# A change to a kernel

A Trainium2 kernel in Tile. Each change is traced through the code before it is run; then its result is given, and at the end why.

## The inputs

The reference program's inputs, by name, type and shape:

~~~text
x: float32 [16, 128, 1024]
ctx_4096: float32 [16, 128, 1024]
L0_xattn_Wq: float32 [1024, 1024]
L0_xattn_bq: float32 [1024]
L0_xattn_Wk: float32 [1024, 256]
L0_xattn_bk: float32 [256]
L0_xattn_Wv: float32 [1024, 256]
L0_xattn_bv: float32 [256]
L0_xattn_Wo: float32 [1024, 1024]
L0_xattn_bo: float32 [1024]
L0_ffn_kernel: bool [1024, 1024]
L0_ffn_scale: float32 []
~~~

## The kernel

This version passes the check below.

~~~python
import math
from contextlib import ExitStack
import concourse.bass as bass
import concourse.tile as tile
from concourse import mybir
from concourse.masks import make_identity
from concourse._compat import with_exitstack
FP = mybir.dt.float32
FR = mybir.dt.float32r
U8 = mybir.dt.uint8
AF = mybir.ActivationFunctionType
ALU = mybir.AluOpType
AX = mybir.AxisListType
PSUM = bass.MemoryType.PSUM
P = 128
EPS = 1e-5
FRACTION_EXC = 0.8
class Stream:
    def __init__(self):
        self.queue, self.events, self.now, self.n = [], [], 0.0, 0
    def add(self, *gens):
        self.queue.extend(gens)
    def later(self, us, fn):
        self.n += 1
        self.events.append((self.now + us, self.n, fn))
    def fire(self):
        event = min(self.events)
        self.events.remove(event)
        self.now += event[2]() or 0.0
    def piece(self):
        while self.queue:
            try:
                self.now += next(self.queue[0])
                return True
            except StopIteration:
                self.queue.pop(0)
        return False
    def run(self, until, keep=lambda: False):
        while self.now < until or keep():
            while self.events and min(self.events)[0] <= self.now:
                self.fire()
            if not self.piece():
                if not self.events:
                    return
                self.fire()
    def drain(self):
        while self.queue or self.events:
            self.run(self.now + 1.0)
def mixed(dense, light, skip=0, every=1):
    for n, us in enumerate(dense):
        yield us
        if n >= skip and (n - skip) % every == 0:
            yield next(light, 0.0)
    yield from light
def once(fn, *args):
    fn(*args)
    yield 0.0
@with_exitstack
def kernel_body(
    ctx: ExitStack,
    tc: tile.TileContext,
    x: bass.AP,
    key_value: bass.AP,
    Wq: bass.AP,
    bq: bass.AP,
    Wk: bass.AP,
    bk: bass.AP,
    Wv: bass.AP,
    bv: bass.AP,
    Wo: bass.AP,
    bo: bass.AP,
    ffn_w: bass.AP,
    ffn_scale: bass.AP,
    out: bass.AP,
):
    nc = tc.nc
    B, S, D = x.shape
    KV = Wk.shape[1]
    F = ffn_w.shape[1]
    HD = 32
    NG = D // KV
    NI = P // HD
    NA = KV // P
    NC = D // P
    XB = 3
    GB = 2
    T = GB * S
    HALF = 512
    assert S == P and F == D and NG == NI and NC == NA * NG
    n_exc = round(D * FRACTION_EXC)
    w_inh = -FRACTION_EXC / (1.0 - FRACTION_EXC)
    scale = 1.0 / math.sqrt(HD)
    const = ctx.enter_context(tc.tile_pool(name="const", bufs=1))
    dram = ctx.enter_context(tc.tile_pool(name="dram", bufs=1, space=bass.MemoryType.DRAM))
    work = ctx.enter_context(tc.tile_pool(name="work", bufs=1))
    small = ctx.enter_context(tc.tile_pool(name="small", bufs=4))
    ps_mm = ctx.enter_context(tc.tile_pool(name="ps_mm", bufs=2, space=PSUM))
    ps_tp = ctx.enter_context(tc.tile_pool(name="ps_tp", bufs=2, space=PSUM))
    ps_sc = ctx.enter_context(tc.tile_pool(name="ps_sc", bufs=4, space=PSUM))
    ident = const.tile([P, P], FP, name="ident")
    make_identity(nc, ident)
    minus_half = const.tile([P, 1], FP, name="minus_half")
    nc.gpsimd.memset(minus_half, -0.5)
    wk_sb = const.tile([P, NC, KV], FP, name="wk_sb")
    wv_sb = const.tile([P, NC, KV], FP, name="wv_sb")
    wf_sb = const.tile([P, NC, F], FR, name="wf_sb")
    bqT = const.tile([P, NA, NG], FP, name="bqT")
    bkT = const.tile([P, NA], FP, name="bkT")
    bv_b = const.tile([P, KV], FP, name="bv_b")
    bo_b = const.tile([P, D], FP, name="bo_b")
    fscale = const.tile([P, 1], FP, name="fscale")
    xs, xns, cs = {}, {}, {}
    def load_ctx(b):
        c_t = work.tile([P, D], FP, tag="ctx", name=f"ctx{b}", bufs=2)
        nc.sync.dma_start(out=c_t, in_=key_value[b])
        cs[b] = c_t
    def load_x(b):
        x_t = work.tile([P, D], FP, tag="xn", name=f"xn{b}", bufs=3)
        nc.sync.dma_start(out=x_t, in_=x[b])
        xns[b] = x_t
    def load_residual(b):
        x_t = work.tile([P, D], FP, tag="x", name=f"x{b}", bufs=XB)
        nc.sync.dma_start(out=x_t, in_=x[b])
        xs[b] = x_t
        for k in range(4):
            cut = slice(k * D // 4, (k + 1) * D // 4)
            stream.later(
                6.0 + 4.0 * k,
                lambda cut=cut: nc.gpsimd.tensor_add(x_t[:, cut], x_t[:, cut], bo_b[:, cut]) and None,
            )
    load_ctx(0)
    nc.sync.dma_start(out=wv_sb, in_=Wv.rearrange("(c p) n -> p c n", p=P))
    load_ctx(1)
    nc.sync.dma_start(out=wk_sb, in_=Wk.rearrange("(c p) n -> p c n", p=P))
    load_x(0)
    load_x(1)
    nc.gpsimd.dma_start(out=bkT, in_=bk)
    nc.gpsimd.dma_start(out=bv_b, in_=bv.partition_broadcast(P))
    nc.gpsimd.dma_start(out=bqT, in_=bq.rearrange("p (a g) -> p a g", a=NA))
    nc.gpsimd.dma_start(out=bo_b, in_=bo.partition_broadcast(P))
    nc.gpsimd.dma_start(out=fscale, in_=ffn_scale.partition_broadcast(P))
    bqs = const.tile([P, NA, NG], FP, name="bqs")
    PIECE = 1024
    RING = 8
    feed, pieces = [], []
    def want(src):
        feed.append(src)
        return len(feed) - 1
    def fetch():
        n = len(pieces)
        if n < len(feed):
            t = work.tile([P, PIECE], FP, tag="piece", name=f"piece{n}", bufs=RING)
            src = feed[n]()
            nc.sync.dma_start(out=t.rearrange("p (c n) -> p c n", c=src.shape[1]), in_=src)
            pieces.append(t)
    def q_block(r, o, k):
        src = Wq.rearrange("(r c p) n -> r p c n", r=2, p=P)[r]
        at = o * HALF + k * HALF // 2
        return src[:, :, at : at + HALF // 2]
    def o_block(r, o, k):
        src = Wo.rearrange("(r k c p) n -> r k p c n", r=2, k=2, p=P)[r, k]
        return src[:, :, o * HALF : (o + 1) * HALF]
    sums = {
        (w, n, k): dram.tile([P, PIECE], FP, name=f"{w}_{n}_{k}")
        for w in "qo"
        for n in range(1, 5)
        for k in range(2)
    }
    def want_sum(w, n, k):
        c = 4 if w == "q" else 2
        return want(lambda: sums[w, n, k].rearrange("p (c n) -> p c n", c=c))
    raws = []
    def load_ffn():
        fw = ffn_w.rearrange("(c p) n -> p c n", p=P)
        for h in range(2):
            raw = work.tile([P, NC // 2, F], U8, tag="x", name=f"raw{h}", bufs=XB)
            nc.sync.dma_start(out=raw, in_=fw[:, h * NC // 2 : (h + 1) * NC // 2])
            raws.append(raw)
    def convert_ffn():
        row_w = const.tile([P, 1], FP, name="row_w")
        nc.gpsimd.memset(row_w, 1.0)
        nc.gpsimd.affine_select(
            out=row_w,
            in_=row_w,
            compare_op=ALU.is_ge,
            fill=w_inh,
            base=n_exc % P - 1,
            pattern=[[0, 1]],
            channel_multiplier=-1,
        )
        for c in range(NC):
            raw = raws[c // (NC // 2)][:, c % (NC // 2)]
            if (c + 1) * P <= n_exc:
                nc.gpsimd.tensor_copy(wf_sb[:, c], raw)
            elif c * P >= n_exc:
                nc.vector.tensor_scalar_mul(wf_sb[:, c], raw, w_inh)
            else:
                nc.vector.tensor_scalar_mul(wf_sb[:, c], raw, row_w)
    def half_stats(stats, src, k):
        nc.vector.bn_stats(stats[:, k], src[:, k * HALF : (k + 1) * HALF])
    def normalize(dst, src, stats, name):
        mv = small.tile([P, 2], FP, tag="mv", name=f"mv_{name}")
        nc.vector.bn_aggr(mv, stats)
        ve = small.tile([P, 1], FP, tag="ve", name=f"ve_{name}")
        nc.vector.tensor_scalar_add(ve, mv[:, 1:2], EPS)
        rstd = small.tile([P, 1], FP, tag="rstd", name=f"rs_{name}")
        nc.gpsimd.tensor_tensor(rstd, ve, minus_half, ALU.pow)
        nc.vector.tensor_scalar(dst, src, mv[:, 0:1], rstd, ALU.subtract, ALU.mult)
    def new_stats(name):
        return small.tile([P, D // HALF, 6], FP, tag="stats", name=f"st_{name}")
    def accumulate(mm, pairs):
        n = len(pairs)
        for k, (lhsT, rhs) in enumerate(pairs):
            nc.tensor.matmul(mm, lhsT=lhsT, rhs=rhs, start=k == 0, stop=k == n - 1)
            if k % 2 == 1 and k < n - 1:
                yield 2 * rhs.shape[-1] / 600
    cTs, xTs, kTs, vs, qTs = {}, {}, {}, {}, {}
    HC = NC // 2
    def turned(store, srcs, grp, h, name, batches=range(GB)):
        if (grp, h) not in store:
            store[grp, h] = work.tile([P, HC, T], FP, tag="tT", name=f"{name}T{grp}_{h}", bufs=3)
        for j in batches:
            b = grp * GB + j
            src = srcs.pop(b) if h == 1 else srcs[b]
            tp = ps_tp.tile([P, HC, P], FP, tag="tp", name=f"tp_{name}{b}_{h}")
            for c in range(HC):
                at = (h * HC + c) * P
                nc.tensor.transpose(tp[:, c], src[:, at : at + P], ident)
            nc.scalar.copy(store[grp, h][:, :, j * S : (j + 1) * S], tp)
            yield 0.45
    def prep_ctx(grp, batches=range(GB)):
        for h in range(2):
            yield from turned(cTs, cs, grp, h, "c", batches)
    def prep_x(grp, h):
        yield from turned(xTs, xns, grp, h, "x")
    def chunk(store, grp, c):
        return store[grp, c // HC][:, c % HC]
    def norm_x(b):
        stats = new_stats(f"a{b}")
        for k in range(D // HALF):
            half_stats(stats, xns[b], k)
        normalize(xns[b], xns[b], stats, f"a{b}")
    def prep_k(grp):
        kT = work.tile([P, NA, T], FP, tag="kT", name=f"kT{grp}", bufs=2)
        kTs[grp] = kT
        for a in range(NA):
            mm = ps_mm.tile([P, T], FP, tag="mm", name=f"k_{grp}_{a}")
            yield from accumulate(
                mm, [(wk_sb[:, c, a * P : (a + 1) * P], chunk(cTs, grp, c)) for c in range(NC)]
            )
            nc.scalar.activation(kT[:, a], mm, AF.Identity, bias=bkT[:, a : a + 1])
            yield 0.85
    def prep_v(grp, batches=range(GB)):
        for j in batches:
            b = grp * GB + j
            v = work.tile([P, KV], FP, tag="v", name=f"v{b}", bufs=4)
            mm = ps_mm.tile([P, KV], FP, tag="mm", name=f"v_{b}")
            yield from accumulate(
                mm, [(chunk(cTs, grp, c)[:, j * S : (j + 1) * S], wv_sb[:, c]) for c in range(NC)]
            )
            nc.vector.tensor_add(v, mm, bv_b)
            vs[b] = v
            yield 0.85
    S4 = [P, NG, S]
    ADD, SUB, MULT = ALU.add, ALU.subtract, ALU.mult
    def prep_q_plain(a, at):
        for j in range(GB):
            qTs[j, a] = work.tile(S4, FP, tag="qT", name=f"qT{j}_{a}", bufs=6)
        for g in range(NG):
            mm = ps_mm.tile([P, GB, S], FP, tag="mm", name=f"q_{a}_{g}")
            k, cols = g // 2, slice(g % 2 * P, (g % 2 + 1) * P)
            yield from accumulate(
                mm,
                [
                    (
                        pieces[at[c // HC, k]].rearrange("p (c n) -> p c n", c=HC)[:, c % HC, cols],
                        chunk(xTs, 0, c),
                    )
                    for c in range(NC)
                ],
            )
            nc.scalar.activation(
                qTs[0, a][:, g], mm[:, 0], AF.Identity, bias=bqs[:, a, g : g + 1], scale=scale
            )
            nc.vector.tensor_scalar(
                qTs[1, a][:, g], mm[:, 1], scale, bqs[:, a, g : g + 1], MULT, ADD
            )
            yield 0.85
    def product(mm, pairs, start):
        for n, (part, some) in enumerate(pairs):
            for k, (lhsT, rhs) in enumerate(some):
                nc.tensor.matmul(
                    mm if part is None else mm[:, part],
                    lhsT=lhsT,
                    rhs=rhs,
                    start=start and n == k == 0,
                    stop=k == len(some) - 1,
                    skip_group_check=True,
                )
                if k % 2 == 1:
                    yield 2 * rhs.shape[-1] / 600
    def seven(name, product_of, read):
        u = ps_mm.tile([P, HALF], FP, tag="mm", name=f"{name}_u")
        yield from product_of("a11 b11", u, True)
        read(u, "c11")
        mm = ps_mm.tile([P, HALF], FP, tag="mm", name=f"{name}_c")
        yield from product_of("a12 b21", mm, True)
        read(mm, "c11")
        yield from product_of("s2 t2", u, False)
        read(u, "c12")
        mm = ps_mm.tile([P, HALF], FP, tag="mm", name=f"{name}_v")
        yield from product_of("s1 t1", mm, True)
        read(mm, "c22")
        yield from product_of("s3 t3", u, False)
        read(u, "c22")
        yield from product_of("s4 b22", mm, False)
        read(mm, "c12")
        yield from product_of("a22 t4", u, False)
        read(u, "c21")
    PRODUCTS = ["a11 b11", "a12 b21", "s2 t2", "s1 t1", "s3 t3", "s4 b22", "a22 t4"]
    def prep_q(grp):
        blocks = {"a11": (0, 0), "a12": (1, 0), "a22": (1, 1)}
        ids = {}
        for prod in PRODUCTS:
            left = prod.split()[0]
            for k in range(2):
                if left in blocks:
                    r, o = blocks[left]
                    ids[prod, k] = want(lambda r=r, o=o, k=k: q_block(r, o, k))
                else:
                    ids[prod, k] = want_sum("q", int(left[1]), k)
        def run():
            half = {}
            for h in range(2):
                for j in range(GB):
                    half[f"b{h + 1}{j + 1}"] = xTs[grp, h][:, :, j * S : (j + 1) * S]
            t = {n: work.tile(S4, FP, tag="comb", name=f"t{n}_{grp}", bufs=4) for n in range(1, 5)}
            def sum_(n, left, right):
                right = t[right] if right in t else half[right]
                nc.vector.tensor_tensor(t[n], half[left], right, SUB)
                half[f"t{n}"] = t[n]
            for us, *args in (
                (1.0, 1, "b12", "b11"),
                (2.5, 2, "b22", 1),
                (7.0, 3, "b22", "b12"),
                (9.5, 4, "b21", 2),
            ):
                stream.later(us, lambda args=args: sum_(*args))
            b0 = grp * GB
            out = {
                f"c{o + 1}{j + 1}": work.tile(S4, FP, tag="qT", name=f"qT{b0 + j}_{o}", bufs=6)
                for o in range(NA)
                for j in range(GB)
            }
            for o in range(NA):
                for j in range(GB):
                    qTs[b0 + j, o] = out[f"c{o + 1}{j + 1}"]
            written = set()
            def product_of(prod, mm, start):
                rhs = half[prod.split()[1]]
                mm = mm.rearrange("p (g n) -> p g n", g=NG)
                for k in range(2):
                    w = pieces[ids[prod, k]].rearrange("p (c n) -> p c n", c=HC)
                    yield from product(
                        mm,
                        [
                            (
                                2 * k + g,
                                [(w[:, c, g * P : (g + 1) * P], rhs[:, c]) for c in range(HC)],
                            )
                            for g in range(2)
                        ],
                        start and k == 0,
                    )
                    fetch()
            def read(mm, c):
                mm = mm.rearrange("p (g n) -> p g n", g=NG)
                if c in written:
                    other = out[c]
                else:
                    other = bqs[:, int(c[1]) - 1].unsqueeze(2).to_broadcast(S4)
                written.add(c)
                nc.vector.scalar_tensor_tensor(out[c], mm, scale, other, MULT, ADD)
            yield from seven(f"q{grp}", product_of, read)
        return run()
    yTs = {}
    def scores(b, a):
        grp, cols = b // GB, slice(b % GB * S, (b % GB + 1) * S)
        qT, kT = qTs[b, a], kTs[grp]
        tiles = [ps_sc.tile([P, NG, S], FP, tag="sc", name=f"sc_{b}_{a}_{i}") for i in range(NI)]
        for g in range(NG):
            for i in range(NI):
                rows = slice(i * HD, (i + 1) * HD)
                nc.tensor.matmul(
                    tiles[i][:, g],
                    lhsT=qT[rows, g],
                    rhs=kT[rows, a, cols],
                    start=True,
                    stop=True,
                )
        return tiles
    def exponentials(b, a, i, tile_):
        n = f"{b}_{a}_{i}"
        negm = small.tile([P, NG], FP, tag="negm", name=f"negm_{n}")
        nc.vector.tensor_reduce(negm, tile_, AX.X, ALU.max, negate=True)
        p = work.tile([P, NG, S], FP, tag="p", name=f"p_{n}", bufs=4)
        total = small.tile([P, NG], FP, tag="total", name=f"total_{n}")
        for g in range(NG):
            nc.scalar.activation(
                p[:, g],
                tile_[:, g],
                AF.Exp,
                bias=negm[:, g : g + 1],
                accum_out=total[:, g : g + 1],
            )
        return p, total
    def divide(b, a, i, p, total):
        inv = small.tile([P, NG], FP, tag="inv", name=f"inv_{b}_{a}_{i}")
        nc.vector.reciprocal(inv, total)
        nc.vector.tensor_mul(p, p, inv.unsqueeze(2).to_broadcast([P, NG, S]))
    def turn(b, a, i, p):
        tp = ps_tp.tile([P, NG, S], FP, tag="tp", name=f"tpp_{b}_{a}_{i}")
        for g in range(NG):
            nc.tensor.transpose(tp[:, g], p[:, g], ident)
        pt = work.tile([P, NG, S], FP, tag="pt", name=f"pt_{b}_{a}_{i}", bufs=4)
        nc.scalar.copy(pt, tp)
        return pt
    def weighted(b, a, pts):
        mm = ps_tp.tile([P, NG, S], FP, tag="tp", name=f"av_{b}_{a}")
        for i in range(NI):
            h = a * NI + i
            nc.tensor.matmul(
                mm[i * HD : (i + 1) * HD],
                lhsT=vs[b][:, h * HD : (h + 1) * HD],
                rhs=pts[i],
                start=True,
                stop=True,
            )
        yTs[b, a] = work.tile(S4, FP, tag="yT", name=f"yT{b}_{a}", bufs=7)
        nc.scalar.copy(yTs[b, a], mm)
    x2Ts, x2ns, x2stats = {}, {}, {}
    def out_proj(grp):
        blocks = {"b11": (0, 0), "b21": (1, 0), "b22": (1, 1)}
        ids = {}
        for prod in PRODUCTS:
            right = prod.split()[1]
            for k in range(2):
                if right in blocks:
                    r, o = blocks[right]
                    ids[prod, k] = want(lambda r=r, o=o, k=k: o_block(r, o, k))
                else:
                    ids[prod, k] = want_sum("o", int(right[1]), k)
        def run():
            b0 = grp * GB
            half = {f"a{j + 1}{a + 1}": yTs.pop((b0 + j, a)) for j in range(GB) for a in range(NA)}
            s = {n: work.tile(S4, FP, tag="comb", name=f"s{n}_{grp}", bufs=4) for n in range(1, 5)}
            def sum_(n, left, right, op):
                left = s[left] if left in s else half[left]
                right = s[right] if right in s else half[right]
                nc.vector.tensor_tensor(s[n], left, right, op)
                half[f"s{n}"] = s[n]
            for us, *args in (
                (1.0, 1, "a22", "a21", ADD),
                (2.5, 2, 1, "a11", SUB),
                (7.0, 3, "a11", "a21", SUB),
                (9.5, 4, "a12", 2, SUB),
            ):
                stream.later(us, lambda args=args: sum_(*args))
            stats = [new_stats(f"f{b0 + j}") for j in range(GB)]
            reads = dict.fromkeys(["c11", "c12", "c21", "c22"], 0)
            def product_of(prod, mm, start):
                lhsT = half[prod.split()[0]]
                for k in range(2):
                    w = pieces[ids[prod, k]].rearrange("p (c n) -> p c n", c=2)
                    for c in range(2):
                        nc.tensor.matmul(
                            mm,
                            lhsT=lhsT[:, 2 * k + c],
                            rhs=w[:, c],
                            start=start and k == c == 0,
                            stop=k == c == 1,
                            skip_group_check=True,
                        )
                    fetch()
                    yield 2 * HALF / 600
            def read(mm, c):
                j, h = int(c[1]) - 1, int(c[2]) - 1
                x_t, cols = xs[b0 + j], slice(h * HALF, (h + 1) * HALF)
                nc.vector.tensor_add(x_t[:, cols], mm, x_t[:, cols])
                reads[c] += 1
                if reads[c] < (1 if c == "c21" else 2):
                    return
                stream.later(1.0, lambda: half_stats(stats[j], x_t, h) and None)
                if c in ("c12", "c21"):
                    x2n = work.tile([P, D], FP, tag="xn", name=f"x2n{b0 + j}", bufs=3)
                    x2ns[b0 + j] = x2n
                    us = 3.0 if c == "c12" else 4.5
                    stream.later(us, lambda: normalize(x2n, x_t, stats[j], f"f{b0 + j}"))
            yield from seven(f"o{grp}", product_of, read)
        return run()
    def ffn_transpose(b):
        hi = work.tile([P, NC, S], FR, tag="x2h", name=f"x2h{b}", bufs=2)
        lo = work.tile([P, NC, S], FR, tag="x2l", name=f"x2l{b}", bufs=2)
        src = x2ns.pop(b)
        x2Ts[b] = (lo, hi)
        for h in range(NC // 4):
            tp = ps_tp.tile([P, 4, P], FP, tag="tp", name=f"tp_f{b}_{h}")
            for j in range(4):
                c = 4 * h + j
                nc.tensor.transpose(tp[:, j], src[:, c * P : (c + 1) * P], ident)
            cut = slice(4 * h, 4 * h + 4)
            nc.scalar.copy(hi[:, cut], tp)
            nc.vector.tensor_tensor(lo[:, cut], tp, hi[:, cut], ALU.subtract)
            yield 0.45
    def ffn(b):
        parts, x_t = x2Ts.pop(b), xs.pop(b)
        for h in range(F // HALF):
            cut = slice(h * HALF, (h + 1) * HALF)
            mm = ps_mm.tile([P, HALF], FP, tag="mm", name=f"f_{b}_{h}")
            pairs = [(part[:, c], wf_sb[:, c, cut]) for c in range(NC) for part in parts]
            for us in accumulate(mm, pairs):
                yield us / 4
            nc.vector.scalar_tensor_tensor(
                x_t[:, cut], mm, fscale, x_t[:, cut], ALU.mult, ALU.add
            )
            yield 0.43
        nc.sync.dma_start(out=out[b], in_=x_t)
    def attend(b, a, length):
        tiles = scores(b, a)
        stream.now += 1.2
        pts = [None] * NI
        for i in range(NI):
            def first(i=i):
                p, total = exponentials(b, a, i, tiles[i])
                stream.later(2.3, lambda: divide(b, a, i, p, total))
                def third():
                    pts[i] = turn(b, a, i, p)
                    return 0.45
                stream.later(length / 2 - 3.0, third)
            stream.later(0.7 + 2.4 * i, first)
        return pts
    def combine(w, k, part):
        if w == "q":
            a11, a12, a21, a22 = [part[r, o] for o in range(2) for r in range(2)]
            ops = [(a22, a21, a22, ADD), (a21, a11, a21, SUB), (a11, a22, a11, SUB), (a12, a12, a11, SUB)]
            order = (a22, a11, a21, a12)
        else:
            b11, b12, b21, b22 = [part[r, o] for r in range(2) for o in range(2)]
            ops = [(b11, b12, b11, SUB), (b12, b22, b12, SUB), (b22, b22, b11, SUB), (b21, b21, b22, SUB)]
            order = (b11, b22, b12, b21)
        for dst, left, right, op in ops:
            for h in range(2):
                cols = slice(h * HALF, (h + 1) * HALF)
                nc.vector.tensor_tensor(dst[:, cols], left[:, cols], right[:, cols], op)
            yield
        for n, t in enumerate(order):
            nc.sync.dma_start(out=sums[w, n + 1, k], in_=t)
    def chain(*gens):
        for gen in gens:
            yield from gen
    def spread(gen, us, then=lambda: None):
        def step():
            if next(gen, "end") != "end":
                stream.later(us, step)
            else:
                then()
        stream.later(us, step)
    def load_o_part(k):
        part = {}
        for r in range(2):
            for o in range(2):
                tag = ("x2h", "x2l")[o]
                t = work.tile([P, PIECE], FP, tag=tag, name=f"wo{k}_{r}_{o}", bufs=2)
                nc.sync.dma_start(out=t.rearrange("p (c n) -> p c n", c=2), in_=o_block(r, o, k))
                part[r, o] = t
        return part
    BLOCKS = [(r, o) for r in range(2) for o in range(2)]
    NGRP = B // GB
    with tc.manual_schedule():
        stream = Stream()
        at_q = {}
        for k in range(2):
            for o in range(2):
                for r in range(2):
                    at_q[r, o, k] = want(lambda r=r, o=o, k=k: q_block(r, o, k))
        qs, os = {1: prep_q(1)}, {}
        for grp in range(NGRP):
            os[grp] = out_proj(grp)
            if grp + 2 < NGRP:
                qs[grp + 2] = prep_q(grp + 2)
        for _ in range(RING):
            fetch()
        o_parts = [load_o_part(0)]
        def plain(a):
            return prep_q_plain(a, {(r, k): at_q[r, a, k] for r in range(2) for k in range(2)})
        for j in range(GB):
            stream.add(prep_ctx(0, [j]), prep_v(0, [j]))
        stream.add(prep_k(0))
        stream.run(0.0, lambda: len(stream.queue) > 1)
        nc.vector.tensor_scalar_mul(bqs, bqT, scale)
        for j in range(GB):
            norm_x(j)
        def sums_of_wo():
            def then():
                o_parts.append(load_o_part(1))
                for j in range(GB):
                    load_ctx(GB + j)
                for j in range(GB):
                    load_x(GB + j)
                load_ffn()
            stream.later(4.0, lambda: spread(combine("o", 0, o_parts[0]), 1.5, then))
        stream.add(prep_x(0, 0), prep_x(0, 1), once(sums_of_wo), plain(0))
        stream.run(0.0, lambda: stream.queue)
        def get_x(b, us):
            load_x(b)
            stream.later(us, lambda: norm_x(b))
        def get_ctx(grp):
            if grp < NGRP:
                for j in range(GB):
                    load_ctx(grp * GB + j)
        def residuals(grp):
            for j in range(GB):
                load_residual(grp * GB + j)
        def sums_of_wq(k):
            def then():
                for _ in range(4):
                    fetch()
                if k == 1:
                    spread(combine("o", 1, o_parts[1]), 2.5)
            spread(combine("q", k, {(r, o): pieces[at_q[r, o, k]] for r, o in BLOCKS}), 1.5, then)
        def between(gen, n, fn, *args):
            for i, us in enumerate(gen):
                yield us
                if i + 1 == n:
                    fn(*args)
        for grp in range(NGRP):
            b0, b1, nxt = grp * GB, grp * GB + 1, grp + 1
            p0, p1 = b0 - 2, b0 - 1
            first, more = grp == 0, nxt < NGRP
            last = grp == NGRP - 1
            length = 17.9 if first else 24.5 if grp < NGRP - 2 else 22.5 if more else 14.0
            if first:
                stream.add(
                    between(plain(1), 9, sums_of_wq, 0),
                    once(sums_of_wq, 1),
                    prep_ctx(nxt),
                    once(get_ctx, nxt + 1),
                    once(norm_x, nxt * GB),
                    prep_k(nxt),
                    once(norm_x, nxt * GB + 1),
                    prep_v(nxt),
                    prep_x(nxt, 0),
                    prep_x(nxt, 1),
                    once(convert_ffn),
                    between(qs[nxt], 30, residuals, grp),
                )
            elif more:
                stream.add(
                    once(get_x, nxt * GB, 14.0),
                    mixed(os[grp - 1], prep_ctx(nxt), 6),
                    once(get_ctx, nxt + 1),
                    prep_k(nxt),
                    mixed(prep_v(nxt), chain(ffn_transpose(p0), ffn_transpose(p1)), 1, 2),
                    once(get_x, nxt * GB + 1, 5.0),
                )
                if nxt < NGRP - 1:
                    stream.add(ffn(p0), mixed(ffn(p1), prep_x(nxt, 0), 12))
                else:
                    stream.add(mixed(ffn(p0), prep_x(nxt, 0), 14))
                stream.add(once(residuals, grp), prep_x(nxt, 1), qs[nxt])
            else:
                stream.add(
                    os[grp - 1],
                    ffn(p1 - 2),
                    ffn_transpose(p0),
                    mixed(ffn(p0), ffn_transpose(p1), 8),
                    once(residuals, grp),
                )
            if not more:
                for q in range(2 * NA):
                    b, a = grp * GB + q % GB, q // GB
                    start = stream.now
                    pts = attend(b, a, 15.0)
                    stream.later(15.0, lambda b=b, a=a, pts=pts: weighted(b, a, pts) or 1.0)
                    stream.run(start + 12.0)
                stream.drain()
                break
            for q in range(2 * NA):
                b, a = grp * GB + q % GB, q // GB
                start = stream.now
                pts = attend(b, a, length)
                if q == 2 * NA - 1:
                    stream.run(start + length - 2.0, lambda: stream.queue)
                else:
                    stream.run(start + length - 2.0)
                stream.run(stream.now, lambda: None in pts)
                weighted(b, a, pts)
                stream.now += 1.0
        stream.add(
            os[NGRP - 1],
            ffn(B - 3),
            ffn_transpose(B - 2),
            mixed(ffn(B - 2), ffn_transpose(B - 1), 8),
            ffn(B - 1),
        )
        stream.drain()
_INS = [
    "x",
    "ctx_4096",
    "L0_xattn_Wq",
    "L0_xattn_bq",
    "L0_xattn_Wk",
    "L0_xattn_bk",
    "L0_xattn_Wv",
    "L0_xattn_bv",
    "L0_xattn_Wo",
    "L0_xattn_bo",
    "L0_ffn_kernel",
    "L0_ffn_scale",
]
_OUTS = [((16, 128, 1024), "float32")]
def kernel(**inputs):
    import numpy as _np
    import concourse.bacc as _bacc
    import concourse.tile as _tile
    from concourse import mybir as _mybir
    from concourse.bass_utils import run_bass_kernel_spmd as _run
    nc = _bacc.Bacc("TRN2", target_bir_lowering=False, num_devices=1)
    arrays, args = {}, []
    for name in _INS:
        a = _np.ascontiguousarray(inputs[name])
        if name == "L0_xattn_Wq":
            a = _np.ascontiguousarray(a.reshape(1024, 2, 4, 4, 32).transpose(0, 1, 3, 2, 4)).reshape(1024, 1024)
        elif name == "L0_xattn_bq":
            a = _np.ascontiguousarray(a.reshape(2, 4, 4, 32).transpose(1, 3, 0, 2)).reshape(128, 8)
        elif name == "L0_xattn_bk":
            a = _np.ascontiguousarray(a.reshape(2, 128).transpose(1, 0))
        elif name == "L0_xattn_Wo":
            a = _np.ascontiguousarray(a.reshape(2, 4, 4, 32, 1024).transpose(0, 2, 1, 3, 4)).reshape(1024, 1024)
        arrays[f"in_{name}_dram"] = a
        args.append(nc.dram_tensor(f"in_{name}_dram", a.shape, _mybir.dt.from_np(a.dtype), kind="ExternalInput").ap())
    for i, (shape, dtype) in enumerate(_OUTS):
        dt = _mybir.dt.from_np(_np.dtype(dtype))
        args.append(nc.dram_tensor(f"out_{i}_dram", shape, dt, kind="ExternalOutput").ap())
    with _tile.TileContext(nc) as tc:
        kernel_body(tc, *args)
    r = _run(nc, [arrays], core_ids=[0])
    got = tuple(r.results[0][f"out_{i}_dram"] for i in range(len(_OUTS)))
    return got[0]
~~~

## The check

Each version is built for the chip and then run in the instruction-level simulator with its race detector on. The run must end, and the outputs must be finite and agree with the reference within bounds. A version can fail by a data race, a semaphore race, a deadlock, NaN or inf, wrong values, a read of memory that it has not written, or a refusal by the build. The simulator fills memory that was never written with NaN and refuses most reads of bytes that still belong to an earlier tile. Tile gives a tile its slot at its first write; tiles of one tag take their slots in the order in which the code first writes them, while other ready work may be reordered; a deadlock over slots is found when the kernel is built.

## Change 1, to the kernel above

~~~diff
--- before.py
+++ after.py
@@ -82,7 +82,7 @@
     NI = P // HD
     NA = KV // P
     NC = D // P
-    XB = 3
+    ROWS = 7
     GB = 2
     T = GB * S
     HALF = 512
@@ -103,7 +103,7 @@
     nc.gpsimd.memset(minus_half, -0.5)
     wk_sb = const.tile([P, NC, KV], FP, name="wk_sb")
     wv_sb = const.tile([P, NC, KV], FP, name="wv_sb")
-    wf_sb = const.tile([P, NC, F], FR, name="wf_sb")
+    wf = {n: const.tile([P, NC // 2, HALF], FR, name=f"wf_{n}") for n in ("b11", "b21", "b22")}
     bqT = const.tile([P, NA, NG], FP, name="bqT")
     bkT = const.tile([P, NA], FP, name="bkT")
     bv_b = const.tile([P, KV], FP, name="bv_b")
@@ -115,17 +115,17 @@
         nc.sync.dma_start(out=c_t, in_=key_value[b])
         cs[b] = c_t
     def load_x(b):
-        x_t = work.tile([P, D], FP, tag="xn", name=f"xn{b}", bufs=3)
+        x_t = work.tile([P, D], FP, tag="rows", name=f"xn{b}", bufs=ROWS)
         nc.sync.dma_start(out=x_t, in_=x[b])
         xns[b] = x_t
-    def load_residual(b):
-        x_t = work.tile([P, D], FP, tag="x", name=f"x{b}", bufs=XB)
+    def load_residual(b, us=4.0):
+        x_t = work.tile([P, D], FP, tag="rows", name=f"x{b}", bufs=ROWS)
         nc.sync.dma_start(out=x_t, in_=x[b])
         xs[b] = x_t
         for k in range(4):
             cut = slice(k * D // 4, (k + 1) * D // 4)
             stream.later(
-                6.0 + 4.0 * k,
+                4.0 + us * k,
                 lambda cut=cut: nc.gpsimd.tensor_add(x_t[:, cut], x_t[:, cut], bo_b[:, cut]) and None,
             )
     load_ctx(0)
@@ -137,21 +137,23 @@
     nc.gpsimd.dma_start(out=bkT, in_=bk)
     nc.gpsimd.dma_start(out=bv_b, in_=bv.partition_broadcast(P))
     nc.gpsimd.dma_start(out=bqT, in_=bq.rearrange("p (a g) -> p a g", a=NA))
-    nc.gpsimd.dma_start(out=bo_b, in_=bo.partition_broadcast(P))
     nc.gpsimd.dma_start(out=fscale, in_=ffn_scale.partition_broadcast(P))
+    nc.sync.dma_start(out=bo_b, in_=bo.partition_broadcast(P))
     bqs = const.tile([P, NA, NG], FP, name="bqs")
     PIECE = 1024
     RING = 8
     feed, pieces = [], []
-    def want(src):
-        feed.append(src)
+    def want(src, dtype=FP):
+        feed.append((src, dtype))
         return len(feed) - 1
     def fetch():
         n = len(pieces)
         if n < len(feed):
-            t = work.tile([P, PIECE], FP, tag="piece", name=f"piece{n}", bufs=RING)
-            src = feed[n]()
-            nc.sync.dma_start(out=t.rearrange("p (c n) -> p c n", c=src.shape[1]), in_=src)
+            src, dtype = feed[n]
+            src = src()
+            t = work.tile([P, PIECE], dtype, tag="piece", name=f"piece{n}", bufs=RING)
+            dst = t.bitcast(FP) if dtype == FR else t
+            nc.sync.dma_start(out=dst.rearrange("p (c n) -> p c n", c=src.shape[1]), in_=src)
             pieces.append(t)
     def q_block(r, o, k):
         src = Wq.rearrange("(r c p) n -> r p c n", r=2, p=P)[r]
@@ -162,18 +164,19 @@
         return src[:, :, o * HALF : (o + 1) * HALF]
     sums = {
         (w, n, k): dram.tile([P, PIECE], FP, name=f"{w}_{n}_{k}")
-        for w in "qo"
+        for w in "qof"
         for n in range(1, 5)
         for k in range(2)
     }
     def want_sum(w, n, k):
         c = 4 if w == "q" else 2
-        return want(lambda: sums[w, n, k].rearrange("p (c n) -> p c n", c=c))
+        dtype = FR if w == "f" else FP
+        return want(lambda: sums[w, n, k].rearrange("p (c n) -> p c n", c=c), dtype)
     raws = []
     def load_ffn():
         fw = ffn_w.rearrange("(c p) n -> p c n", p=P)
         for h in range(2):
-            raw = work.tile([P, NC // 2, F], U8, tag="x", name=f"raw{h}", bufs=XB)
+            raw = work.tile([P, NC // 2, F], U8, tag="rows", name=f"raw{h}", bufs=ROWS)
             nc.sync.dma_start(out=raw, in_=fw[:, h * NC // 2 : (h + 1) * NC // 2])
             raws.append(raw)
     def convert_ffn():
@@ -188,14 +191,40 @@
             pattern=[[0, 1]],
             channel_multiplier=-1,
         )
+        weights = [1.0] * NC
         for c in range(NC):
-            raw = raws[c // (NC // 2)][:, c % (NC // 2)]
-            if (c + 1) * P <= n_exc:
-                nc.gpsimd.tensor_copy(wf_sb[:, c], raw)
-            elif c * P >= n_exc:
-                nc.vector.tensor_scalar_mul(wf_sb[:, c], raw, w_inh)
-            else:
-                nc.vector.tensor_scalar_mul(wf_sb[:, c], raw, row_w)
+            if (c + 1) * P > n_exc:
+                weights[c] = w_inh if c * P >= n_exc else row_w
+        low, high = slice(0, HALF), slice(HALF, F)
+        def convert(dst, c, cols):
+            src = raws[c // HC][:, c % HC, cols]
+            nc.scalar.activation(dst[:, c % HC], src, AF.Copy, scale=weights[c])
+        for c in range(HC):
+            stream.later(4.0 * c, lambda c=c: convert(wf["b11"], c, low))
+            stream.later(4.0 * c + 1.3, lambda c=c: convert(wf["b21"], c + HC, low))
+            stream.later(4.0 * c + 2.6, lambda c=c: convert(wf["b22"], c + HC, high))
+        def sums_of(k):
+            t = {}
+            for c in range(2 * k, 2 * k + 2):
+                upper, lower, w = raws[0][:, c], raws[1][:, c], weights[c + HC]
+                for n in range(1, 5):
+                    tag = ("x2h", "x2l")[n % 2]
+                    t[n, c] = work.tile([P, HALF], FR, tag=tag, name=f"wft{n}_{c}", bufs=4)
+                nc.vector.tensor_tensor(t[1, c], upper[:, high], upper[:, low], ALU.subtract)
+                yield
+                for n, src, other in (
+                    (3, lower[:, high], upper[:, high]),
+                    (2, lower[:, high], t[1, c]),
+                    (4, lower[:, low], t[2, c]),
+                ):
+                    nc.vector.scalar_tensor_tensor(
+                        t[n, c], src, w, other, ALU.mult, ALU.subtract
+                    )
+                    yield
+            for (n, c), src in t.items():
+                cols = slice(c % 2 * HALF, (c % 2 + 1) * HALF)
+                nc.sync.dma_start(out=sums["f", n, k][:, cols], in_=src.bitcast(FP))
+        spread(sums_of(0), 1.8, lambda: spread(sums_of(1), 1.8))
     def half_stats(stats, src, k):
         nc.vector.bn_stats(stats[:, k], src[:, k * HALF : (k + 1) * HALF])
     def normalize(dst, src, stats, name):
@@ -436,7 +465,7 @@
                 start=True,
                 stop=True,
             )
-        yTs[b, a] = work.tile(S4, FP, tag="yT", name=f"yT{b}_{a}", bufs=7)
+        yTs[b, a] = work.tile(S4, FP, tag="yT", name=f"yT{b}_{a}", bufs=6)
         nc.scalar.copy(yTs[b, a], mm)
     x2Ts, x2ns, x2stats = {}, {}, {}
     def out_proj(grp):
@@ -492,39 +521,108 @@
                     return
                 stream.later(1.0, lambda: half_stats(stats[j], x_t, h) and None)
                 if c in ("c12", "c21"):
-                    x2n = work.tile([P, D], FP, tag="xn", name=f"x2n{b0 + j}", bufs=3)
+                    x2n = work.tile([P, D], FP, tag="rows", name=f"x2n{b0 + j}", bufs=ROWS)
                     x2ns[b0 + j] = x2n
                     us = 3.0 if c == "c12" else 4.5
                     stream.later(us, lambda: normalize(x2n, x_t, stats[j], f"f{b0 + j}"))
             yield from seven(f"o{grp}", product_of, read)
         return run()
     def ffn_transpose(b):
-        hi = work.tile([P, NC, S], FR, tag="x2h", name=f"x2h{b}", bufs=2)
-        lo = work.tile([P, NC, S], FR, tag="x2l", name=f"x2l{b}", bufs=2)
         src = x2ns.pop(b)
-        x2Ts[b] = (lo, hi)
         for h in range(NC // 4):
-            tp = ps_tp.tile([P, 4, P], FP, tag="tp", name=f"tp_f{b}_{h}")
+            tp = ps_tp.tile(S4, FP, tag="tp", name=f"tp_f{b}_{h}")
             for j in range(4):
                 c = 4 * h + j
                 nc.tensor.transpose(tp[:, j], src[:, c * P : (c + 1) * P], ident)
-            cut = slice(4 * h, 4 * h + 4)
-            nc.scalar.copy(hi[:, cut], tp)
-            nc.vector.tensor_tensor(lo[:, cut], tp, hi[:, cut], ALU.subtract)
+            x2Ts[b, h] = work.tile(S4, FP, tag="x2T", name=f"x2T{b}_{h}", bufs=4)
+            nc.scalar.copy(x2Ts[b, h], tp)
             yield 0.45
-    def ffn(b):
-        parts, x_t = x2Ts.pop(b), xs.pop(b)
-        for h in range(F // HALF):
-            cut = slice(h * HALF, (h + 1) * HALF)
-            mm = ps_mm.tile([P, HALF], FP, tag="mm", name=f"f_{b}_{h}")
-            pairs = [(part[:, c], wf_sb[:, c, cut]) for c in range(NC) for part in parts]
-            for us in accumulate(mm, pairs):
-                yield us / 4
-            nc.vector.scalar_tensor_tensor(
-                x_t[:, cut], mm, fscale, x_t[:, cut], ALU.mult, ALU.add
-            )
-            yield 0.43
-        nc.sync.dma_start(out=out[b], in_=x_t)
+    def ffn(grp):
+        ids = {}
+        for prod in PRODUCTS:
+            right = prod.split()[1]
+            if right not in wf:
+                for k in range(2):
+                    ids[prod, k] = want_sum("f", int(right[1]), k)
+        half, parts = {}, {}
+        def operand(n):
+            if n in half:
+                return half[n]
+            if n[0] == "a":
+                half[n] = x2Ts.pop((grp * GB + int(n[1]) - 1, int(n[2]) - 1))
+            else:
+                left, right, op = {
+                    "s1": ("a22", "a21", ADD),
+                    "s2": ("s1", "a11", SUB),
+                    "s3": ("a11", "a21", SUB),
+                    "s4": ("a12", "s2", SUB),
+                }[n]
+                left, right = operand(left), operand(right)
+                half[n] = work.tile(S4, FP, tag="comb", name=f"x{n}_{grp}", bufs=4)
+                nc.vector.tensor_tensor(half[n], left, right, op)
+            return half[n]
+        def split(n):
+            if n not in parts:
+                src = operand(n)
+                hi = work.tile(S4, FR, tag="x2h", name=f"x2h{grp}_{n}", bufs=4)
+                lo = work.tile(S4, FR, tag="x2l", name=f"x2l{grp}_{n}", bufs=4)
+                nc.scalar.copy(hi, src)
+                nc.vector.tensor_tensor(lo, src, hi, SUB)
+                parts[n] = lo, hi
+            return parts[n]
+        def prepare():
+            for n, (us, what, arg) in enumerate(
+                (
+                    (0.3, split, "a11"),
+                    (1.2, operand, "s1"),
+                    (2.0, operand, "s2"),
+                    (2.8, split, "a12"),
+                    (3.6, split, "s2"),
+                    (4.6, split, "s1"),
+                    (5.6, operand, "s3"),
+                    (6.6, operand, "s4"),
+                )
+            ):
+                stream.later(us, lambda what=what, arg=arg: what(arg) and None)
+        def run():
+            b0 = grp * GB
+            reads = dict.fromkeys(["c11", "c12", "c21", "c22"], 0)
+            done = [0]
+            def product_of(prod, mm, start):
+                left, right = prod.split()
+                lhsTs = split(left)
+                for c in range(HC):
+                    if right in wf:
+                        w = wf[right][:, c]
+                    else:
+                        w = pieces[ids[prod, c // 2]][:, c % 2 * HALF : (c % 2 + 1) * HALF]
+                    for part in lhsTs:
+                        nc.tensor.matmul(
+                            mm,
+                            lhsT=part[:, c],
+                            rhs=w,
+                            start=start and c == 0 and part is lhsTs[0],
+                            stop=c == HC - 1 and part is lhsTs[1],
+                            skip_group_check=True,
+                        )
+                    if c % 2 == 1 and right not in wf:
+                        fetch()
+                    yield 0.47
+                done[0] += 1
+                if done[0] <= 3:
+                    late = ("s3", "s4", "a22")[done[0] - 1]
+                    stream.later(0.2, lambda: split(late) and None)
+            def read(mm, c):
+                j, h = int(c[1]) - 1, int(c[2]) - 1
+                x_t, cols = xs[b0 + j], slice(h * HALF, (h + 1) * HALF)
+                nc.vector.scalar_tensor_tensor(
+                    x_t[:, cols], mm, fscale, x_t[:, cols], MULT, ADD
+                )
+                reads[c] += 1
+                if c == "c21" or c == "c12" and reads[c] == 2:
+                    nc.sync.dma_start(out=out[b0 + j], in_=xs.pop(b0 + j))
+            yield from seven(f"f{grp}", product_of, read)
+        return prepare, run()
     def attend(b, a, length):
         tiles = scores(b, a)
         stream.now += 1.2
@@ -550,11 +648,12 @@
             order = (b11, b22, b12, b21)
         for dst, left, right, op in ops:
             for h in range(2):
-                cols = slice(h * HALF, (h + 1) * HALF)
-                nc.vector.tensor_tensor(dst[:, cols], left[:, cols], right[:, cols], op)
+                nc.vector.tensor_tensor(dst[h], left[h], right[h], op)
             yield
         for n, t in enumerate(order):
-            nc.sync.dma_start(out=sums[w, n + 1, k], in_=t)
+            for h in range(2):
+                cols = slice(h * HALF, (h + 1) * HALF)
+                nc.sync.dma_start(out=sums[w, n + 1, k][:, cols], in_=t[h])
     def chain(*gens):
         for gen in gens:
             yield from gen
@@ -569,11 +668,15 @@
         part = {}
         for r in range(2):
             for o in range(2):
-                tag = ("x2h", "x2l")[o]
-                t = work.tile([P, PIECE], FP, tag=tag, name=f"wo{k}_{r}_{o}", bufs=2)
-                nc.sync.dma_start(out=t.rearrange("p (c n) -> p c n", c=2), in_=o_block(r, o, k))
-                part[r, o] = t
+                part[r, o] = []
+                for c in range(2):
+                    tag = ("x2h", "x2l")[o]
+                    t = work.tile([P, HALF], FP, tag=tag, name=f"wo{k}_{r}_{o}_{c}", bufs=4)
+                    nc.sync.dma_start(out=t, in_=o_block(r, o, k)[:, c])
+                    part[r, o].append(t)
         return part
+    def halves(t):
+        return [t[:, :HALF], t[:, HALF:]]
     BLOCKS = [(r, o) for r in range(2) for o in range(2)]
     NGRP = B // GB
     with tc.manual_schedule():
@@ -583,11 +686,18 @@
             for o in range(2):
                 for r in range(2):
                     at_q[r, o, k] = want(lambda r=r, o=o, k=k: q_block(r, o, k))
-        qs, os = {1: prep_q(1)}, {}
-        for grp in range(NGRP):
-            os[grp] = out_proj(grp)
-            if grp + 2 < NGRP:
-                qs[grp + 2] = prep_q(grp + 2)
+        qs, os, fs = {1: prep_q(1)}, {}, {}
+        for grp in range(1, NGRP):
+            os[grp - 1] = out_proj(grp - 1)
+            if grp == NGRP - 1:
+                fs[grp - 2] = ffn(grp - 2)
+            if grp < NGRP - 2:
+                fs[grp - 1] = ffn(grp - 1)
+            if grp + 1 < NGRP:
+                qs[grp + 1] = prep_q(grp + 1)
+        os[NGRP - 1] = out_proj(NGRP - 1)
+        for grp in (NGRP - 2, NGRP - 1):
+            fs[grp] = ffn(grp)
         for _ in range(RING):
             fetch()
         o_parts = [load_o_part(0)]
@@ -620,14 +730,14 @@
                     load_ctx(grp * GB + j)
         def residuals(grp):
             for j in range(GB):
-                load_residual(grp * GB + j)
+                load_residual(grp * GB + j, 1.0 if grp == 0 else 4.0)
         def sums_of_wq(k):
             def then():
                 for _ in range(4):
                     fetch()
                 if k == 1:
-                    spread(combine("o", 1, o_parts[1]), 2.5)
-            spread(combine("q", k, {(r, o): pieces[at_q[r, o, k]] for r, o in BLOCKS}), 1.5, then)
+                    spread(combine("o", 1, o_parts[1]), 2.5, convert_ffn)
+            spread(combine("q", k, {ro: halves(pieces[at_q[(*ro, k)]]) for ro in BLOCKS}), 1.5, then)
         def between(gen, n, fn, *args):
             for i, us in enumerate(gen):
                 yield us
@@ -651,30 +761,34 @@
                     prep_v(nxt),
                     prep_x(nxt, 0),
                     prep_x(nxt, 1),
-                    once(convert_ffn),
-                    between(qs[nxt], 30, residuals, grp),
+                    between(qs[nxt], 20, residuals, grp),
                 )
             elif more:
+                prepare, run = fs[grp - 1]
                 stream.add(
-                    once(get_x, nxt * GB, 14.0),
+                    once(get_x, nxt * GB, 9.0),
+                    once(get_x, nxt * GB + 1, 19.0),
                     mixed(os[grp - 1], prep_ctx(nxt), 6),
                     once(get_ctx, nxt + 1),
-                    prep_k(nxt),
-                    mixed(prep_v(nxt), chain(ffn_transpose(p0), ffn_transpose(p1)), 1, 2),
-                    once(get_x, nxt * GB + 1, 5.0),
+                    mixed(prep_k(nxt), ffn_transpose(p0), 4, 2),
+                    mixed(
+                        prep_v(nxt),
+                        chain(ffn_transpose(p1), once(prepare if nxt < NGRP - 1 else int)),
+                        1,
+                        2,
+                    ),
                 )
                 if nxt < NGRP - 1:
-                    stream.add(ffn(p0), mixed(ffn(p1), prep_x(nxt, 0), 12))
+                    stream.add(mixed(run, prep_x(nxt, 0), 22, 2))
                 else:
-                    stream.add(mixed(ffn(p0), prep_x(nxt, 0), 14))
+                    stream.add(prep_x(nxt, 0))
                 stream.add(once(residuals, grp), prep_x(nxt, 1), qs[nxt])
             else:
                 stream.add(
-                    os[grp - 1],
-                    ffn(p1 - 2),
-                    ffn_transpose(p0),
-                    mixed(ffn(p0), ffn_transpose(p1), 8),
-                    once(residuals, grp),
+                    between(os[grp - 1], 11, fs[grp - 2][0]),
+                    fs[grp - 2][1],
+                    once(load_residual, b0, 2.0),
+                    once(load_residual, b1, 2.0),
                 )
             if not more:
                 for q in range(2 * NA):
@@ -696,12 +810,20 @@
                 stream.run(stream.now, lambda: None in pts)
                 weighted(b, a, pts)
                 stream.now += 1.0
+        a, b = NGRP - 2, NGRP - 1
         stream.add(
-            os[NGRP - 1],
-            ffn(B - 3),
-            ffn_transpose(B - 2),
-            mixed(ffn(B - 2), ffn_transpose(B - 1), 8),
-            ffn(B - 1),
+            mixed(
+                between(os[b], 11, fs[a][0]),
+                chain(ffn_transpose(a * GB), ffn_transpose(a * GB + 1)),
+                2,
+            ),
+            mixed(
+                fs[a][1],
+                chain(ffn_transpose(b * GB), ffn_transpose(b * GB + 1), once(fs[b][0])),
+                14,
+                3,
+            ),
+            fs[b][1],
         )
         stream.drain()
 _INS = [
~~~

### Trace

1. Hunks in order.
   - `XB` becomes `ROWS = 7`. `wf_sb` becomes three quarter blocks `wf`. Tags `xn` and `x` merge into `rows`. Bias-add timing changes, and `bo_b` loads from the sync queue.
   - `want`/`fetch` carry a dtype, and `sums` gains `"f"` DRAM tiles.
   - `convert_ffn` becomes timed ScalarE conversions plus `sums_of`. `yT` drops to 6 buffers.
   - `ffn_transpose` writes `x2T` (4). `ffn` becomes a seven-product form using `comb`, `x2h`, `x2l`.
   - `combine` and `load_o_part` work in halves. Feed order, queues, last group and tail are rearranged.

2. SBUF bytes per partition.
   - const: 512 + 8192 + 8192 + 24576 + 4096 + 1024 + 6·32 = 46784.
   - work: ctx 8192, rows 28672, piece 32768, tT 12288, kT 4096, v 4096, comb 8192, qT 12288, p 8192, pt 8192, yT 12288, x2T 8192, x2h 8192, x2l 8192 = 163840.
   - small: (6·32 + 64)·4 = 1024.
   - The total is 211648. The Trainium skill's SBUF page leaves about 208 KiB after the descriptor scratch, so about 1,200 bytes remain. PSUM stays 2+2+4 = 8 banks.

3. Algebra of the weight side. `t1` = upper high − upper low = b12−b11. `t3` = w·lower high − upper high = b22−b12. `t2` = b22−t1 and `t4` = b21−t2. `combine("o")` yields the same four in order (b11, b22, b12, b21). The left side repeats s1..s4 of `out_proj`. `operand("s2")` recurses to s1 first, and each `x2Ts.pop` result is kept in `half`, so no double pop.

4. Row weights. n_exc = 819, so chunks 0..5 get 1.0, chunk 6 gets `row_w`, chunk 7 gets −4. `convert(wf["b21"], c + HC, low)` reads `raws[1][:, c]` and writes `dst[:, c]`. Every `sums_of` result is an integer of magnitude at most 1275, so a rounded format loses little or nothing there.

5. Could the FR pieces be illegal? `dst = t.bitcast(FP)` keeps both DMA sides FP, which avoids the cast that only SWDGE can do. Both matmul operands are FR. Whether the builder demands a rounding producer for such bytes is not shown; the writer `wft` did produce FR values.

6. Feed order against use. Creation: os0, fs0, qs2, ..., os4, fs4, qs6, os5, qs7, os6, fs5, os7, fs6, fs7. Groups 1..5 run os, f, q; group 6 runs os5, qs7; group 7 runs os6, fs5; the tail runs os7, fs6, fs7. These match. Each f contributes 8 pieces (t2, t1, t3, t4) and calls `fetch` 8 times, at `c % 2 == 1` when `right not in wf`.

7. Is an `"f"` sum fetched before it is written? Pieces 0..7 are q, 8..21 qs1, 22..35 os0, 36.. fs0. Eight initial fetches, 4+4 in `then`, and 14 in qs1 give 30. Piece 36 is the seventh fetch of os0 and 37 the eighth, about 14 µs into group 1.
   - Group 0: `sums_of_wq(1)` near 19, plus 7.5 and 12.5 puts `convert_ffn` near 39, or 43 with quantisation lag. Two spreads of 9·1.8 end near 80.
   - Remaining queue after 19 is about 41 µs of work at roughly 13 per 17, so group 0 ends near 74, and piece 37 (k=1) comes near 88. Piece 36 (k=0) needs only the write near 61. Ordered, with single-digit microseconds to spare.

8. `rows`, first trips: xn0, xn1, xn2, xn3, raw0, raw1, x0, then x1 after xn0 is finished. Group 1: xn4, xn5 join x0, x1, raw0, raw1 = 6; raws are finished near 80, before the x2n0 and x2n1 writes in os0's last products and just after.
   - Middle: x 2 + xn 2 + x2n 2 = 6; residuals follow `run`.
   - Group 6: x10, x11, xn14, xn15, x12, x13 = 6, x2n10/11 having been transposed.
   - Group 7 after fs5: x12..x15 and x2n12/13 = 6. Tail: x2n14 makes at most 7, and the four transposes after skip 2 release x2n12/13. No slot cycle.

9. Is x2n transposed before `normalize`? x2n0 is normalised 3.0 after the c12 read; product 7 alone takes 3.4. x2n1 comes 4.5 after c21; `prep_k` takes 6.8 before `ffn_transpose(p1)`. In the tail, skip 14 gives 14·0.47 = 6.6. Written first in each case.

10. `x2h`/`x2l`, four slots each. `load_o_part` takes 4 per tag, `sums_of(k)` takes 4 per tag, and k=1 starts after k=0's DMAs are issued. In `ffn`: a11, a12, s2, s1 fill the slots; s3, s4, a22 follow `done` 1, 2, 3, whose products are a11, a12, s2. fs7's `prepare` lands at n=26; its fourth split, at 4.6 µs, comes after fs6's a22 product.

11. `comb` and `x2T` in the tail. `prepare` at os7's 11th yield sits inside the s4 product. xs1, xs2 replace s1, s2, already used; xs4 comes 6.6 µs later, after s4's last matmul. Group 7's x2T writes start at n=14; group 6's a22 split was queued 0.2 after `done` 3 at 12 yields, and its slot is needed only by the fourth transpose tile. Closed by `late`.

12. a11's and a21's last reader is the s3 event 7.0 µs into os. Emitted earlier.

13. PSUM accumulation: `u` starts once and accumulates; `mm` "c" is read before "v" takes a bank. `start` is set only on c=0 and the first part, so one `first_mm` per bank group, as the Trainium skill's PSUM page requires. Lights mixed into f use only `tp`.

14. Output: c12's second read follows both c11 reads; c21 follows both c22 reads. `xs.pop` then is the last use. Bias adds end 7 µs after `residuals(0)`, with 36 q yields left; group 7's are emptied by `stream.drain()`. `bo_b` is written by an early DMA.

15. Operands: ScalarE Copy with a `[P,1]` scale, and VectorE with U8 inputs and an FP pointer scalar, match what the skill says the engines take. GpSimd touches no PSUM.

16. Weighing: no fault found. The riskiest new access is the fetch of `sums["f", 2, 1]`, closed by the chain from `spread(combine("o", 1, o_parts[1]), 2.5, convert_ffn)` finishing before the eighth fetch of os0. Remaining doubt lies in that margin and in the builder's view of bitcast FR pieces. A pass is forecast.

Verdict before the run: it passes the check (chance of passing: 77 in 100).

### Result

The version passed the check. It also gave the right result on a Trainium2 chip.

## Why change 1 passed

A near version deadlocked:

~~~text
DeadlockException: Deadlock detected!
Tile xs4_5_6483 (needed by I-6484, InstTensorTensor from kernel.py::562) is waiting for a slot of tag 'comb' of pool 'work' (bufs=4); all of that tag's slots are held by t1_7_6428, t2_7_6429, xs2_5_6388, xs3_5_6469.
Tile piece228_6543 (needed by I-6544, InstDMACopy from kernel.py::156) is waiting for a slot of tag 'piece' of pool 'work' (bufs=8); all of that tag's slots are held by piece220_6151, piece221_6164, piece222_6178, piece223_6194, piece224_6465, piece225_6489, piece226_6504, piece227_6531.
If the tiles on a line above must be live at the same time, raise bufs= for their tag or give some of them another tag.
[cut]
~~~

From that version to this one:

~~~diff
--- before.py
+++ after.py
@@ -689,7 +689,7 @@
         qs, os, fs = {1: prep_q(1)}, {}, {}
         for grp in range(1, NGRP):
+            os[grp - 1] = out_proj(grp - 1)
             if grp == NGRP - 1:
                 fs[grp - 2] = ffn(grp - 2)
-            os[grp - 1] = out_proj(grp - 1)
             if grp < NGRP - 2:
                 fs[grp - 1] = ffn(grp - 1)
@@ -772,5 +772,10 @@
                     once(get_ctx, nxt + 1),
                     mixed(prep_k(nxt), ffn_transpose(p0), 4, 2),
-                    mixed(prep_v(nxt), chain(ffn_transpose(p1), once(prepare)), 1, 2),
+                    mixed(
+                        prep_v(nxt),
+                        chain(ffn_transpose(p1), once(prepare if nxt < NGRP - 1 else int)),
+                        1,
+                        2,
+                    ),
                 )
                 if nxt < NGRP - 1:
@@ -781,8 +786,8 @@
             else:
                 stream.add(
+                    between(os[grp - 1], 11, fs[grp - 2][0]),
                     fs[grp - 2][1],
                     once(load_residual, b0, 2.0),
                     once(load_residual, b1, 2.0),
-                    os[grp - 1],
                 )
             if not more:
@@ -809,6 +814,6 @@
         stream.add(
             mixed(
-                os[b],
-                chain(ffn_transpose(a * GB), ffn_transpose(a * GB + 1), once(fs[a][0])),
+                between(os[b], 11, fs[a][0]),
+                chain(ffn_transpose(a * GB), ffn_transpose(a * GB + 1)),
                 2,
             ),
~~~

The easiest place to break is `comb`: four slots shared by `out_proj`, `prep_q` and the new `ffn`. Groups 1 to 5 run `prepare`, then the ffn products, then `qs[nxt]`, so the `xs` tiles are read before `t1` to `t4` are needed. Group 6 puts off `fs[5]` to group 7 but still runs `qs[7]`.

The near version called `prepare` in group 6 all the same. `xs3_5` is read by `split("s3")`, which comes only in the later run. `xs2_5` is read by `xs4_5` itself. The message shows both, with `t1_7` and `t2_7`, holding every slot that `xs4_5_6483` waits for. Recounting the feed gives `qs[7]` pieces 216 to 229, so `piece228` and its holders all belong to that q product. Likely, its PSUM reads stand behind I-6484 on VectorE, so neither `t1_7` nor `t2_7` is freed.

Here `once(prepare if nxt < NGRP - 1 else int)` makes no `xs` tile in group 6. `between(os[grp - 1], 11, fs[grp - 2][0])` makes them in group 7, where no q follows. The feed loop puts `os[6]` before `fs[5]` to match. The rule, that a tile waits until a slot of its tag is free, comes from the message. The version passed, and was right on a chip.

The trace in hindsight. The forecast was right, but the deciding place was only half traced. Step 6 matched the feed (group 6 "runs os5, qs7", group 7 "os6, fs5"). Step 11 tested `comb` only "in the tail"; no step asked whether `xs` tiles of `fs[5]` live through `qs[7]`, and none cites the `int` line.

Step 9 is false in "skip 14 gives 14·0.47 = 6.6": `mixed` yields n = 0 to 14 first, so 15·0.47 = 7.05, which only widens the margin.

The recounts of 211648 bytes, 30 fetches and 36 remaining q yields hold. Step 7 rests on estimated clock times. The result settles that margin and the doubt of step 5 about bitcast FR pieces.

To carry over. When a work generator is put off to a later group while its preparation step stays, list every tile that the preparation writes and check that these, together with the tiles that other users of that tag hold before the delayed readers run, fit in its slots.
